# A change to a kernel

A Trainium2 kernel in raw Bass for eight cores. Each change is traced through the code before it is run; then its result is given, and at the end why.

## The inputs

From the reference program:

~~~python
kernel_name = 'mk_decoder_preln_d1_seqx_r8_e34ec3'
~~~

The reference program's inputs, by name, type and shape, before any split over the cores:

~~~text
x: float32 [16, 128, 256]
ctx_512: float32 [16, 128, 64]
L0_attn_W_qkv: float32 [256, 3072]
L0_attn_W_out: float32 [2048, 256]
L0_attn_s: float32 [1, 8, 4]
L0_xattn_Wq: float32 [2048, 256]
L0_xattn_w_kc_q: float32 [16, 128, 192]
L0_xattn_w_kc_kv: float32 [16, 128, 64]
L0_xattn_W_qr: float32 [16, 192, 64]
L0_xattn_W_kr: float32 [16, 64, 64]
L0_xattn_Wo: float32 [256, 2048]
L0_ffn_router_w: float32 [8, 256]
L0_ffn_norm_w: float32 [256]
L0_ffn_gate_w: float32 [8, 256, 128]
L0_ffn_up_w: float32 [8, 256, 128]
L0_ffn_down_w: float32 [8, 128, 256]
~~~

## The kernel

This version passes the check below. Parts that the changes do not touch are left out, as marked.

~~~python
import numpy as np
import concourse.bass as bass
from concourse import mybir
from contextlib import ExitStack
F32 = mybir.dt.float32
F32R = mybir.dt.float32r
I32 = mybir.dt.int32
ALU = mybir.AluOpType
ACT = mybir.ActivationFunctionType
AX = mybir.AxisListType
NCORES = 8
BATCHES = 16
NB = BATCHES // NCORES
P = 128
D = 256
DC = D // P
HD = 64
# ... lines 18 to 20 left out
SU, CU = 4, 2
SELF = NB * SU
UNITS = SELF + NB * CU
NSTAGE = 6
# ... lines 25 to 64 stand in the diff
def decoder_layer(nc, x, ctx, wqkv, wout, sink, wqr_t, wkr_t, wkcq_t, wq, wkckv, wo_t, router, norm_w,
                  experts, ident, mask, rope, rope_c, tri, out):
    with ExitStack() as stack:
        def sb(name, shape, dt=F32):
            return stack.enter_context(nc.sbuf_tensor(name, shape, dt))
        def sem(name):
            return stack.enter_context(nc.semaphore(name))
        def bank(name):
            return stack.enter_context(nc.psum_tensor(name, [P, 512], F32))
        def over(name, shape, dt, host, skip):
# ... lines 75 to 81 stand in the diff
        wout_sb = [sb(f"wout_{x}", [P, 16, D], F32R) for x in ("hi", "lo")]
        wqr_sb = sb("wqr_sb", [96, 2, 16, HD])
# ... lines 84 to 93 left out
        mask_sb = sb("mask_sb", [P, P])
# ... lines 95 to 100 stand in the diff
        router_f = sb("router_f", [P, DC, 8])
        router_w = [sb(f"router_w_{x}", [P, DC, 8], F32R) for x in ("hi", "lo")]
        tri_sb = sb("tri_sb", [P, 8, 8])
        X = sb("X", [P, NB, D])
# ... lines 105 to 111 stand in the diff
        ln_rs = [sb(f"ln_rs{part}", [P, NB, 2]) for part in range(3)]
        ln_also = [sb(f"ln_also{part}", [P, NB]) for part in range(3)]
# ... lines 114 to 128 stand in the diff
        table_keeper = sb("table_keeper", [P, 1])
        neg_peak, row_sum, inv_sum = [sb(name, [P, 4, 8]) for name in ("neg_peak", "row_sum", "inv_sum")]
        probs_t = [sb(f"probs_t{j}", [P, 512]) for j in range(2)]
        head_out = [[sb(f"head_out{i}_{x}", [P, 4, P], F32R) for x in ("hi", "lo")] for i in range(2)]
# ... lines 133 to 147 left out
        y_ps = bank("y_ps")
        ld_x, ld_const, ld_ident, ld_ctx = sem("ld_x"), sem("ld_const"), sem("ld_ident"), sem("ld_ctx")
        ld_rope = sem("ld_rope")
        ld_stage = [sem(f"ld_stage{i}") for i in range(NSTAGE)]
        ld_wkcq = [sem(f"ld_wkcq{v}") for v in range(2)]
        ld_wq = [sem(f"ld_wq{half}") for half in range(2)]
# ... lines 154 to 165 stand in the diff
        inv_ready, normed, last_normed = [sem(x) for x in ("inv_ready", "normed", "last_normed")]
        p_turned, p_t0_ready, p_t1_ready = sem("p_turned"), sem("p_t0_ready"), sem("p_t1_ready")
        pv_done, o_hi, o_ready, o_used = sem("pv_done"), sem("o_hi"), sem("o_ready"), sem("o_used")
        g_done, g_out, b_done, b_out = sem("fold_g_done"), sem("fold_g_out"), sem("fold_b_done"), sem("fold_b_out")
# ... lines 170 to 178 left out
        hidden_first, hidden_ready = sem("hidden_first"), sem("hidden_ready")
        h_turned, h_t_hi, h_t_ready = sem("h_turned"), sem("h_t_hi"), sem("h_t_ready")
        down_done, y_added = sem("down_done"), sem("y_added")
        def flat(t):
            return t[:].rearrange("p a b -> p (a b)")
        def landing(k):
            return stage[k % NSTAGE][:], (ld_stage[k % NSTAGE], 16 * (k // NSTAGE + 1))
        def split_place(k):
            if SPLIT_OUT <= k < SPLIT_FFN:
                return [flat(w)[:, (k - SPLIT_OUT) * 1024:(k - SPLIT_OUT + 1) * 1024] for w in wout_sb]
# ... lines 189 to 196 stand in the diff
        def proj_bank(*item):
            return proj_ps[BANKS.index(item) % 2]
        def wait_turn_bank(pe, *item):
            i = TURNS.index(item) - 2
            if i < 0:
                return
# ... lines 203 to 212 stand in the diff
                pe.wait_ge(p_t1_ready, which + 1)
            elif kind == "kv":
                pe.wait_ge(kv_ready, which + 1)
            else:
                pe.wait_ge(h_t_ready, which + 1)
        def wait_proj_bank(pe, *item):
            i = BANKS.index(item) - 2
# ... lines 220 to 229 stand in the diff
                pe.wait_ge(free, which + 1)
        def hidden_there(i):
            return (hidden_first, i + 1) if i < 2 else (hidden_ready, i - 1)
        def gate_bank(i):
            return proj_bank("gate", i) if i % 2 == 0 else score_ps[0]
        def up_bank(i):
# ... lines 236 to 247 stand in the diff
            return n == 0 or last_of_batch(n - 1)
        def scaled_here(part, b):
            return part == 1 and b == 0
# ... lines 251 to 258 left out
        def nothing():
            pass
        block = stack.enter_context(nc.Block())
# ... lines 262 to 279 stand in the diff
            load_chunk(2, wqkv[:, 2])
            for k in range(3, NPROJ):
# ... lines 282 to 286 left out
            sp.dma_start(ctx_sb[:], ctx.rearrange("b l d -> l b d")).then_inc(ld_ctx, 16)
            sp.dma_start(rope_c_sb[:], rope_c).then_inc(ld_ctx, 16)
            for dst, src in ((router_sb, router), (norm_sb, norm_w), (tri_sb, tri)):
# ... lines 290 to 302 stand in the diff
            sp.dma_start(wkckv_sb[:], wkckv).then_inc(ld_wkckv, 16)
# ... lines 304 to 310 left out
        def _(pe):
            def turn(dst, src):
                return nc.tensor.transpose(dst, src, ident_sb[:])
            def accumulate(ps, pairs, start, stop, left_lo, between=nothing, right_lo=None):
                for i, (left, right) in enumerate(pairs):
                    nc.tensor.matmul(ps, left[0], right[0], start=start and i == 0, stop=False)
                    if right_lo is None:
                        nc.tensor.matmul(ps, left[0], right[1], start=False, stop=False)
                if right_lo is not None:
                    pe.wait_ge(*right_lo)
                    for left, right in pairs:
                        nc.tensor.matmul(ps, left[0], right[1], start=False, stop=False)
                between()
                pe.wait_ge(*left_lo)
                for i, (left, right) in enumerate(pairs):
                    last = nc.tensor.matmul(ps, left[1], right[0], start=False, stop=stop and i == len(pairs) - 1)
                return last
            def turn_norm(k):
                pe.wait_ge(xn_ready, k + 1)
                if k < 2 * NB:
                    wait_turn_bank(pe, "ln", k)
                else:
                    pe.wait_ge(x_added, k - NB + 1)
                ps = norm_bank(k)
# ... lines 335 to 373 stand in the diff
                if n:
# ... lines 375 to 501 left out
            def logits(b):
                pe.wait_ge(xn_t_ready, 2 * NB + b + 1)
                pe.wait_ge(rw_ready, 4)
                accumulate(y_ps[:, 0:8],
                           [([t[:, c, :] for t in xn_t[b]], [w[:, c, :] for w in router_w]) for c in range(DC)],
                           True, True, (xn_t_ready, 2 * NB + b + 1)).then_inc(logit_done, 1)
            def experts_gate(b, half):
                i, cols = 2 * b + half, slice(half * 512, (half + 1) * 512)
# ... lines 510 to 516 stand in the diff
                else:
# ... lines 518 to 541 left out
            def experts_out(b, half, between=nothing):
# ... lines 543 to 548 left out
                accumulate((pv_ps, y_ps)[b][:, 0:D],
# ... lines 550 to 589 stand in the diff
                    turn_norm(2)
                if n == 9:
                    weigh_values(7)
                if n in (6, 8, 9):
# ... lines 594 to 601 stand in the diff
                    project_out(n - 3)
# ... lines 603 to 643 left out
        def _(dve):
# ... lines 645 to 673 left out
            def also(part, seqs):
                nc.vector.tensor_scalar(ln_also[part][:, seqs], ln_rs[part][:, seqs, 0], ALSO_TIMES[part], None,
                                        ALU.mult).then_inc(scale_ready, 1)
            def first_norms():
# ... lines 678 to 683 left out
                for b in range(NB):
# ... lines 685 to 691 stand in the diff
                dve.wait_ge(o_used, (SU * (i + 1)) if i < NB else SELF + CU * (i - NB + 1))
                nc.vector.tensor_tensor(X[:, b, :], y_ps[:, 0:D], X[:, b, :], ALU.add).then_inc(x_added, 1)
# ... lines 694 to 719 left out
            def steps_of(chain, count):
# ... lines 721 to 757 stand in the diff
                    dve.wait_ge(p_turned, 2 * (n - 3))
                b = batch_of(n)
# ... lines 760 to 766 stand in the diff
                    for i in range(4):
                        h = 4 * half + i
# ... lines 769 to 775 stand in the diff
# ... lines 776 to 798 left out
            def take_heads(n):
                dve.wait_ge(o_hi, n + 1)
                hi, lo = head_out[n % 2]
                low_half(flat(lo), pv_ps[:], flat(hi)).then_inc(o_ready, 1)
            def fold_b_out(v):
# ... lines 804 to 811 stand in the diff
                nc.vector.tensor_copy(fold_a[:, :, 2 * t:2 * t + 2, :],
                                      proj_bank("a", t)[:].rearrange("p (c i k) -> p c i k", c=DC, i=2))\
                    .then_inc(a_out, 1)
            def fold_n_out(t):
                dve.wait_ge(n_hi, t + 1)
                hi, lo = [flat(w)[:, t * 512:(t + 1) * 512] for w in fold_n]
# ... lines 818 to 827 left out
            def router(b):
# ... lines 829 to 841 left out
                own = r_log[:, :, None].to_broadcast([P, 8, 8])
                nc.vector.tensor_tensor(r_gt[:], other, own, ALU.is_gt)
                yield from step(nc.vector.tensor_tensor(r_eq[:], other, own, ALU.is_equal))
# ... lines 845 to 851 stand in the diff
# ... lines 852 to 883 left out
            def take_hidden(b, half):
                dve.wait_ge(h_t_hi, 2 * b + half + 1)
                hi, lo = hidden_t[half]
# ... lines 887 to 891 left out
# ... lines 892 to 910 stand in the diff
                if n and n != 7:
# ... lines 912 to 925 stand in the diff
# ... lines 926 to 964 left out
        def _(act):
# ... lines 966 to 1007 stand in the diff
                nc.scalar.activation(k_t[b][:, 0, :], turn_bank("kv", b)[:, 0:P], ACT.Copy).then_inc(kv_ready, 1)
# ... lines 1009 to 1059 left out
            def router_exp(b):
                act.wait_ge(r_arg_ready, b + 1)
# ... lines 1062 to 1068 stand in the diff
                                     scale=ln_also[2][:, b:b + 1]).then_inc(gate_tanh, 1)
# ... lines 1070 to 1082 left out
            def take_hidden(b, half):
# ... lines 1084 to 1086 left out
                    act.wait_ge(down_done, i - 1)
# ... lines 1088 to 1113 stand in the diff
                    if n >= 2 and n not in (3, 7, 9):
                        take_weights(n - 2)
                    if n == 9:
                        take_heads(7)
                        fold_n_out(2)
                    if n == 7:
                        take_latent_queries(1)
# ... lines 1121 to 1130 stand in the diff
                    take_weights(n - 2, both=True)
                if n == 7:
# ... lines 1133 to 1140 stand in the diff
                    fold_a_out(2)
# ... lines 1142 to 1177 left out
        def _(pool):
            def normalise(n):
                for half in range(halves_of(n)):
                    pool.wait_ge(inv_ready, parts_done(n, half))
                    heads = heads_in(n, half)
                    if n == UNITS - 1 and half == 1:
                        heads = slice(4, 6)
                    count = heads.stop - heads.start
# ... lines 1186 to 1201 stand in the diff
                nc.gpsimd.tensor_tensor(lo, landing(k)[0], hi.bitcast(F32), ALU.subtract)\
                    .then_inc(split_lo(k)[0], 1)
# ... lines 1204 to 1211 left out
            def rotate_latents():
# ... lines 1213 to 1220 left out
                for side in range(2):
                    nc.gpsimd.tensor_tensor(latents[:, :, side, 0:half], ctx_cos[:, :, 0:half], ctx_sb[:, :, half:HD],
                                            ALU.add)
# ... lines 1224 to 1240 stand in the diff
                    rotate_latents()
# ... lines 1242 to 1250 left out
    rope = np.stack([np.stack([cos, cos], 1), np.stack([-sin, sin], 1)], 1)
# ... lines 1252 to 1265 left out
    wqkv = banks.reshape(DC, P, NPROJ, 512).transpose(1, 2, 0, 3).reshape(P, NPROJ, 1024)
    wout = L0_attn_W_out.reshape(4, 2, 4, HD, D).transpose(0, 2, 1, 3, 4).reshape(2048, D)
    sink = L0_attn_s.reshape(4, 2, 4).transpose(0, 2, 1).reshape(32)
    rope, rope_c = _rope_tables()
# ... lines 1270 to 1295 left out
    split = {"x", "ctx"}
# ... lines 1297 to 1307 left out
~~~

## The check

Each version is built for the chip and then run in the instruction-level simulator with its race detector on. The run must end, and the outputs must be finite and agree with the reference within bounds. A version can fail by a data race, a semaphore race, a deadlock, NaN or inf, wrong values, a read of memory that it has not written, or a refusal by the build. The simulator fills memory that was never written with NaN and refuses most reads of bytes that still belong to an earlier tile.

## Change 1, to the kernel above

~~~diff
--- before.py
+++ after.py
@@ -25,40 +25,28 @@
 ROOT_MAGIC = 0x5f3759df
 ALSO_TIMES = [HD ** -0.5, -1.0, 0.5]
 RSTEPS = 8
-WARM = (0, 0)
-PROJ = ["k", "q0", "q1", "q2", "q3", "v"]
+PROJ = ["k", "q0", "v", "q1", "q2", "q3"]
 ROPED = ["k", "q0", "q1", "q2", "q3"]
-NPROJ, NROPE = len(PROJ), len(ROPED)
-ROPE_BUF = {"k": 0, "q0": 1, "q1": 2, "q2": 0, "q3": 2}
-ROPE_BEFORE = {"k": 3 - NROPE, "q0": 1 - NROPE, "q1": 4 - NROPE, "q2": 0, "q3": 2}
+NPROJ = len(PROJ)
+FIRST_PIECES = [("k", 0), ("k", 1), ("q0", 0), ("q0", 1), ("v", 0)]
+UNIT_PIECES = {0: [("q1", 0), ("q1", 1), ("v", 1)], 1: [("q2", 0), ("q2", 1)], 2: [("q3", 0), ("q3", 1)]}
+PIECES = FIRST_PIECES + [piece for u in range(3) for piece in UNIT_PIECES[u]]
+PARTNER = [row ^ 1 for row in range(32)]
 SPLIT_OUT, SPLIT_FFN, NSPLIT = 6, 10, 16
 EXPERT_ORDER = [4, 5, 0, 1, 2, 3]
 OUT_STEP = {1: 0, 2: 1, 3: 2, 4: 3}
 EXPERT_STEP = {5: [0], 6: [1], 7: [2], 8: [3], 10: [4, 5]}
-def self_inputs(n):
-    b, u = divmod(n, SU)
-    own = lambda *what: [(b, w) for w in what]
-    next_ = lambda *what: [(b + 1, w) for w in what if b + 1 < NB]
-    if n >= SELF:
-        return [], [], []
-    return [(own("q2", "q3") if b == 0 else own("q2"), own("q2"), own("q1")),
-            (own("v") if b == 0 else own("q3", "v"), own("q3"), own("q2")),
-            (next_("k", "q0"), next_("k", "q0"), own("q3")),
-            (next_("q1"), next_("q1"), next_("k", "q0"))][u]
-TURNS = [("ln", 0), ("k", 0), ("q0", 0)]
-BANKS = [("proj", 0, s) for s in range(3)]
+TURNS = [("ln", 0), ("ln", 1), ("rope", 0), ("rs", 0)]
+BANKS = [("proj", *piece) for piece in FIRST_PIECES]
 MID = {3: [("b", 0)], 5: [("at", 1)], 6: [("a", 1)], 7: [("a", 3)], 8: [("n", 0)], 9: [("n", 2)]}
 EARLY = {5: [("a", 0)], 6: [("at", 3)]}
 LATE = {1: [("g", 0)], 2: [("g", 1)], 3: [("b", 1)], 4: [("at", 0)], 5: [("at", 2)], 6: [("a", 2)],
         7: [("cq", 0), ("cq", 1)], 8: [("n", 1)]}
 for _n in range(10):
-    _made, _, _turned = self_inputs(_n)
-    _qk = [(_w, _b) for _b, _w in _turned] + ([("ln", 1)] if _n == 1 else [])
-    _weights = [("p0", _n - 2), ("p1", _n - 2)] if _n >= 2 else []
-    TURNS += _weights + _qk if _n == 3 else _qk + _weights
+    TURNS += [("p0", _n - 2), ("p1", _n - 2)] if _n >= 2 else []
     TURNS += {5: [("kv", 0)], 7: [("ln", 2)], 8: [("kv", 1)]}.get(_n, [])
-    _banks = [("proj", _b, PROJ.index(_w)) for _b, _w in _made]
-    BANKS += _banks[:1] + MID.get(_n, []) + EARLY.get(_n, []) + _banks[1:] + LATE.get(_n, [])
+    BANKS += [("proj", *_piece) for _piece in UNIT_PIECES.get(_n, [])]
+    BANKS += MID.get(_n, []) + EARLY.get(_n, []) + LATE.get(_n, [])
 TURNS += [("p0", 8), ("p1", 8), ("ln", 3), ("p0", 9), ("p1", 9), ("p0", 10), ("p1", 10), ("p0", 11), ("p1", 11),
           ("h", 0), ("h", 1), ("h", 2), ("h", 3)]
 BANKS += [("n", 3), ("cq", 3), ("gate", 0), ("up", 0), ("gate", 2), ("up", 2)]
@@ -75,7 +63,8 @@
             return nc.alloc_sbuf_tensor_at(name, shape, dt, offset=nc.lookup_mloc(host).addr + skip)
         stage = [sb(f"stage{i}", [P, 1024]) for i in range(NSTAGE)]
         big_w = [sb(f"big_w_{x}", [P, 6144], F32R) for x in ("hi", "lo")]
-        wqkv_sb = [w[:].rearrange("p (s c n) -> p s c n", s=NPROJ, c=DC) for w in big_w]
+        q_both = over("q_both", [P, SU, NB, 4, P], F32, "big_w_hi", 0)
+        paired_w = over("paired_w", [P, len(ROPED), DC, 4, 2, HD // 2, 2], F32, "big_w_lo", 0)
         gate_sb = [w[:, 0:2048].rearrange("p (c n) -> p c n", c=DC) for w in big_w]
         up_sb = [w[:, 2048:4096].rearrange("p (c n) -> p c n", c=DC) for w in big_w]
         down_sb = [w[:, 4096:6144].rearrange("p (e n) -> p e n", e=8) for w in big_w]
@@ -95,6 +84,8 @@
         no_mask = sb("no_mask", [P, P])
         sink_sb = sb("sink_sb", [P, 32])
         rope_sb = sb("rope_sb", [P, 2, 2, 16])
+        rope_w = sb("rope_w", [P, 2, 2, 32, 2])
+        rope_t = sb("rope_t", [P, 2, P])
         rope_c_sb = sb("rope_c_sb", [P, 2, HD])
         router_sb = sb("router_sb", [P, DC, 8])
         norm_sb = sb("norm_sb", [P, DC])
@@ -105,7 +96,7 @@
         xn_both = sb("xn", [P, 2, D])
         xn = [xn_both[:, i, :] for i in range(2)]
         xn_t = [[sb(f"xn_t{i}_{x}", [P, DC, P], F32R) for x in ("hi", "lo")] for i in range(2)]
-        xn_whole = sb("xn_whole", [P, DC, P])
+        xn_whole = sb("xn_whole", [P, DC, NB, P])
         xn_tf = [over(f"xn_tf{i}", [P, DC, P], F32, f"xn_t{i}_hi", 0) for i in range(2)]
         ln_st = sb("ln_st", [P, 6, 6])
         ln_mv = sb("ln_mv", [P, 6, 2])
@@ -114,15 +105,17 @@
         ln_square = sb("ln_square", [P, NB])
         ln_both = sb("ln_both", [P, NB])
         root = [sb(f"root_{x}", [P, NB]) for x in ("var", "half", "guess", "fix")]
-        q_t = [sb(f"q_t{i}", [P, 4, P]) for i in range(2)]
-        k_t = [sb(f"k_t{i}", [P, SU, P]) for i in range(2)]
+        k_both = sb("k_both", [P, NB, SU, P])
+        k_t = [k_both[:, b] for b in range(NB)]
+        latent_q = [sb(f"latent_q{i}", [P, 4, P]) for i in range(2)]
+        scaled_rope = sb("scaled_rope", [P, 2, NB, P])
+        partner = [sb(f"partner{i}", [P, 2, NB, P]) for i in range(2)]
+        rs_wide = partner[0][:, 0]
         v_n = [sb(f"v_n{i}", [P, 8, HD]) for i in range(2)]
         ctx_sb = sb("ctx_sb", [P, NB, HD])
         ctx_cos = sb("ctx_cos", [P, NB, HD])
         latents = sb("latents", [P, NB, 2, HD])
-        roped = [sb(f"roped{i}", [P, 8, 4, 16]) for i in range(3)]
-        fold_b = [over("fold_b0", [P, 512], F32, "xn", 0), over("fold_b1", [P, 512], F32, "roped1", 0)]
-        rot = [sb(f"rot{i}", [P, 2, 8, 2, 16]) for i in range(2)]
+        fold_b = [over("fold_b0", [P, 512], F32, "xn", 0), sb("fold_b1", [P, 512])]
         rows = [sb(f"probs{i}", [P, 8, P + 2]) for i in range(4)]
         probs = [r[:, :, 0:P] for r in rows]
         gate_keeper = sb("gate_keeper", [P, 8])
@@ -154,12 +147,16 @@
         ld_wqr, ld_wkr, ld_wo, ld_wkckv = [sem(f"ld_{x}") for x in ("wqr", "wkr", "wo", "wkckv")]
         ld_ffn = sem("ld_ffn")
         stored = sem("stored")
-        w_hi, qkv_lo, wout_lo, expert_lo = [sem(f"w_{x}") for x in ("hi", "qkv_lo", "wout_lo", "expert_lo")]
+        w_hi, wout_lo, expert_lo = [sem(f"w_{x}") for x in ("hi", "wout_lo", "expert_lo")]
         x_added, stats, norm_step, scale_ready = [sem(x) for x in ("x_added", "stats", "norm_step", "scale_ready")]
         xn_ready, ln_turned, xn_t_hi, xn_t_ready = sem("xn_ready"), sem("ln_turned"), sem("xn_t_hi"), sem("xn_t_ready")
         projected, v_out = sem("projected"), sem("v_out")
-        plain_out, rot_done, roped_done, qk_turned = sem("plain_out"), sem("rot_done"), sem("roped_done"), sem("qk_turned")
-        k_ready, q_ready = sem("k_ready"), sem("q_ready")
+        rope_plain, rope_laid, rope_turned, rope_turned_out = [
+            sem(x) for x in ("rope_plain", "rope_laid", "rope_turned", "rope_turned_out")]
+        rs_ready, rs_turned, rope_scaled = sem("rs_ready"), sem("rs_turned"), sem("rope_scaled")
+        paired, ld_first_half = sem("paired"), sem("ld_first_half")
+        swapped, cos_done = sem("swapped"), sem("cos_done")
+        sin_done, roped = [[sem(f"{x}{b}") for b in range(NB)] for x in ("sin_done", "roped")]
         zeroed = sem("zeroed")
         sink_ready = sem("sink_ready")
         scored, peaked, exped = sem("scored"), sem("peaked"), sem("exped")
@@ -189,8 +186,6 @@
             k = k if k < SPLIT_OUT else EXPERT_ORDER[k - SPLIT_FFN]
             return [w[:, k * 1024:(k + 1) * 1024] for w in big_w]
         def split_lo(k):
-            if k < SPLIT_OUT:
-                return qkv_lo, k + 1
             return (wout_lo, k - SPLIT_OUT + 1) if k < SPLIT_FFN else (expert_lo, k - SPLIT_FFN + 1)
         def turn_bank(*item):
             return turn_ps[TURNS.index(item) % 2]
@@ -203,10 +198,10 @@
             kind, which = TURNS[i]
             if kind == "ln":
                 pe.wait_ge(xn_t_ready, which + 1)
-            elif kind == "k":
-                pe.wait_ge(k_ready, which + 1)
-            elif kind[0] == "q":
-                pe.wait_ge(q_ready, SU * which + int(kind[1]) + 1)
+            elif kind == "rope":
+                pe.wait_ge(rope_turned_out, 1)
+            elif kind == "rs":
+                pe.wait_ge(rope_scaled, 1)
             elif kind == "p0":
                 pe.wait_ge(p_t0_ready, which + 1)
             elif kind == "p1":
@@ -220,10 +215,11 @@
             if i < 0:
                 return
             kind, which = BANKS[i][0], BANKS[i][-1]
-            if kind == "proj" and PROJ[which] == "v":
-                pe.wait_ge(v_out, BANKS[i][1] + 1)
+            if kind == "proj" and BANKS[i][1] == "v":
+                pe.wait_ge(v_out, which + 1)
             elif kind == "proj":
-                pe.wait_ge(rot_done, NROPE * BANKS[i][1] + which + 1)
+                pe.wait_ge(swapped, roped_piece(BANKS[i][1], which) + 1)
+                pe.wait_ge(cos_done, roped_piece(BANKS[i][1], which) + 1)
             else:
                 free = {"g": g_out, "b": b_out, "at": at_out, "a": a_out, "n": n_out, "cq": cq_ready,
                         "gate": silu_ready, "up": up_read}[kind]
@@ -236,12 +232,19 @@
             return proj_bank("up", i) if i % 2 == 0 else score_ps[1]
         def latent_query_bank(i):
             return score_ps[0] if i == CU else proj_bank("cq", i)
-        def proj_scale(b, what):
-            return ln_also[0][:, b:b + 1] if what[0] == "q" else ln_rs[0][:, b, 0:1]
+        def pairings(what, half):
+            return half + 1 if what == "k" else ROPED.index(what) + 2
+        def roped_piece(what, half):
+            return 2 * ROPED.index(what) + half
+        def piece_number(what, which):
+            return PIECES.index((what, which)) + 1
+        def roped_into(what, half):
+            into = k_both if what == "k" else q_both[:, int(what[1])]
+            return into[:, :, 2 * half:2 * half + 2, :].rearrange("p b m t -> p m b t")
         def norm_bank(k):
             return turn_bank("ln", k)[:, 0:D] if k < 2 * NB else y_ps[:, D:2 * D]
         def queries_of(n):
-            return q_t[n % 2]
+            return q_both[:, n % SU, n // SU] if n < SELF else latent_q[n % 2]
         def last_of_batch(n):
             return n in (SU - 1, SELF - 1, SELF + CU - 1, UNITS - 1)
         def first_of_batch(n):
@@ -262,18 +265,22 @@
         @block.sync
         def _(sp):
             def load_chunk(k, src):
-                if k >= NSTAGE:
+                if NSTAGE <= k < NSTAGE + NPROJ:
+                    what = PROJ[k - NSTAGE]
+                    sp.wait_ge(*((projected, piece_number("v", 1)) if what == "v" else (paired, pairings(what, 1))))
+                elif k >= NSTAGE:
                     sp.wait_ge(*split_lo(k - NSTAGE))
-                    if k - NSTAGE < NPROJ:
-                        sp.wait_ge(projected, k - NSTAGE + 1)
                 place, (loaded, _) = landing(k)
                 sp.dma_start(place, src).then_inc(loaded, 16)
             def load_expert(i):
                 load_chunk(SPLIT_FFN + i, experts[:, EXPERT_ORDER[i]])
             sp.dma_start(X[:], x.rearrange("b s d -> s b d")).then_inc(ld_x, 16)
+            sp.dma_start(rope_sb[:], rope).then_inc(ld_rope, 16)
             sp.dma_start(ident_sb[:], ident).then_inc(ld_ident, 16)
-            load_chunk(0, wqkv[:, 0])
-            sp.dma_start(rope_sb[:], rope).then_inc(ld_rope, 16)
+            halves = [w.rearrange("p (c h n) -> p h c n", c=DC, h=2) for w in (landing(0)[0], wqkv[:, 0])]
+            for half in range(2):
+                sp.dma_start(halves[0][:, half], halves[1][:, half])\
+                    .then_inc((ld_first_half, ld_stage[0])[half], 16)
             load_chunk(1, wqkv[:, 1])
             sp.dma_start(mask_sb[:], mask).then_inc(ld_const, 16)
             sp.dma_start(sink_sb[:], sink.partition_broadcast(P)).then_inc(ld_const, 16)
@@ -290,13 +297,12 @@
                 sp.dma_start(dst[:], src).then_inc(ld_ffn, 16)
             for k in range(3):
                 load_chunk(SPLIT_OUT + k, wout[:, k])
-            sp.wait_ge(projected, NPROJ + PROJ.index("q0") + 1)
+            sp.wait_ge(projected, piece_number("q3", 1))
             sp.dma_start(wq_sb[:, 0:8], wq[:, 0:8]).then_inc(ld_wq[0], 16)
             load_chunk(SPLIT_OUT + 3, wout[:, 3])
             sp.wait_ge(g_done, 2)
             sp.dma_start(wo_sb[:], wo_t).then_inc(ld_wo, 16)
             load_expert(0)
-            sp.wait_ge(projected, NPROJ + PROJ.index("q2") + 1)
             sp.dma_start(wq_sb[:, 8:16], wq[:, 8:16]).then_inc(ld_wq[1], 16)
             load_expert(1)
             sp.wait_ge(b_done, 2)
@@ -335,39 +341,52 @@
                 for c in range(DC):
                     last = turn(ps[:, c * P:(c + 1) * P], xn[k % 2][:, c * P:(c + 1) * P])
                 last.then_inc(ln_turned, 1)
-            def project(b, what):
+            def turn_rope():
+                pe.wait_ge(rope_laid, 2)
+                wait_turn_bank(pe, "rope", 0)
+                for x in range(2):
+                    last = turn(turn_bank("rope", 0)[:, x * P:(x + 1) * P],
+                                rope_w[:, x].rearrange("p j e a -> p (j e a)"))
+                last.then_inc(rope_turned, 1)
+            def turn_scales():
+                pe.wait_ge(rs_ready, 1)
+                wait_turn_bank(pe, "rs", 0)
+                for b in range(NB):
+                    last = turn(turn_bank("rs", 0)[:, b * P:(b + 1) * P], rs_wide[:, b, :])
+                last.then_inc(rs_turned, 1)
+            def project(what, half, between=nothing):
                 seq = PROJ.index(what)
-                wait_proj_bank(pe, "proj", b, seq)
-                if b == 0:
-                    pe.wait_ge(xn_t_ready, 1)
-                    place, loaded = landing(seq)
-                    pe.wait_ge(*loaded)
-                    chunk = place.rearrange("p (c n) -> p c n", c=DC)
+                wait_proj_bank(pe, "proj", what, half)
+                pe.wait_ge(paired, pairings(what, half))
+                chunk = paired_w[:, ROPED.index(what)].rearrange("p c m j e a -> p c m (j e a)")
+                for m in range(2):
                     for c in range(DC):
-                        last = nc.tensor.matmul(proj_bank("proj", b, seq)[:], xn_whole[:, c, :], chunk[:, c, :],
+                        last = nc.tensor.matmul(proj_bank("proj", what, half)[:, m * NB * P:(m + 1) * NB * P],
+                                                chunk[:, c, 2 * half + m],
+                                                xn_whole[:, c].rearrange("p b t -> p (b t)"),
                                                 start=c == 0, stop=c == DC - 1)
-                    last.then_inc(projected, 1)
-                    return
-                if seq == 0:
-                    pe.wait_ge(xn_t_hi, b)
-                pe.wait_ge(w_hi, seq + 1)
-                accumulate(proj_bank("proj", b, seq)[:],
-                           [([t[:, c, :] for t in xn_t[b]], [w[:, seq, c, :] for w in wqkv_sb]) for c in range(DC)],
-                           True, True, (xn_t_ready, b + 1), right_lo=split_lo(seq)).then_inc(projected, 1)
-            def turn_qk(b, what):
-                pe.wait_ge(roped_done, b * NROPE + ROPED.index(what) + 1)
-                wait_turn_bank(pe, what, b)
-                ps = turn_bank(what, b)
-                src = roped[ROPE_BUF[what]][:].rearrange("p a b c -> p (a b c)")
-                for m in range(4):
-                    last = turn(ps[:, m * P:(m + 1) * P], src[:, m * P:(m + 1) * P])
-                last.then_inc(qk_turned, 1)
+                    if m == 0:
+                        between()
+                last.then_inc(projected, 1)
+            def project_values(b):
+                seq = PROJ.index("v")
+                wait_proj_bank(pe, "proj", "v", b)
+                place, loaded = landing(seq)
+                pe.wait_ge(*loaded)
+                chunk = place.rearrange("p (c n) -> p c n", c=DC)
+                for c in range(DC):
+                    last = nc.tensor.matmul(proj_bank("proj", "v", b)[:], xn_whole[:, c, b, :], chunk[:, c, :],
+                                            start=c == 0, stop=c == DC - 1)
+                last.then_inc(projected, 1)
+            def make(what, which):
+                if what == "v":
+                    project_values(which)
+                else:
+                    project(what, which)
             def scores(n):
                 b, u = batch_of(n), n % SU if n < SELF else 0
                 if n < SELF:
-                    pe.wait_ge(q_ready, n + 1)
-                    if u == 0:
-                        pe.wait_ge(k_ready, b + 1)
+                    pe.wait_ge(roped[b], roped_piece(f"q{u}", 1) + 1)
                 else:
                     pe.wait_ge(cq_ready, n - SELF + 1)
                     pe.wait_ge(kv_ready, b + 1)
@@ -510,7 +529,7 @@
                 if i == 0:
                     pe.wait_ge(expert_lo, 4)
                 if half == 0:
-                    pe.wait_ge(xn_t_hi, NB + b)
+                    pe.wait_ge(xn_t_hi, b + 1)
                     wait_proj_bank(pe, "gate", i)
                 elif b == 0:
                     pe.wait_ge(peaked, 2 * UNITS)
@@ -550,40 +569,28 @@
                            [([t[:, e, :] for t in hidden_t[half]], [w[:, 4 * half + e, :] for w in down_sb])
                             for e in range(4)],
                            half == 0, half == 1, (h_t_ready, 2 * b + half + 1), between).then_inc(down_done, 1)
-            def keep_busy(count):
-                for _ in range(count):
-                    nc.tensor.matmul(y_ps[:, 0:P], no_mask[:], no_mask[:], start=True, stop=True)
-            pe.wait_ge(zeroed, 1)
-            keep_busy(WARM[0])
             pe.wait_ge(ld_ident, 16)
-            turn_norm(0)
-            keep_busy(WARM[1])
-            project(0, "k")
-            project(0, "q0")
-            turn_qk(0, "k")
-            project(0, "q1")
-            turn_qk(0, "q0")
+            for b in range(NB):
+                turn_norm(b)
+            turn_rope()
+            pe.wait_ge(xn_t_ready, NB)
+            for what, which in FIRST_PIECES:
+                if (what, which) == ("k", 0):
+                    project(what, which, turn_scales)
+                else:
+                    make(what, which)
             for n in range(10):
-                made, _, turned = self_inputs(n)
                 scores(n)
                 if n == 8:
                     project_out(4)
-                for b, what in turned if n != 3 else ():
-                    turn_qk(b, what)
-                if n == 1:
-                    turn_norm(1)
                 if n >= 3:
                     weigh_values(n - 3)
-                for b, what in made[:1] if n != 3 else ():
-                    project(b, what)
+                for what, which in UNIT_PIECES.get(n, []):
+                    make(what, which)
                 if n >= 2:
                     turn_weights(n - 2, MID.get(n, ()) if n < 9 else ())
                 if n == 9:
                     fold_outputs(2)
-                for b, what in turned if n == 3 else ():
-                    turn_qk(b, what)
-                for b, what in made if n == 3 else ():
-                    project(b, what)
                 for piece, i in EARLY.get(n, ()):
                     fill[piece](i)
                 if n == 7:
@@ -594,8 +601,6 @@
                     project_out(n - 3)
                 if n == 8:
                     turn_latents(1)
-                for b, what in made[1:]:
-                    project(b, what)
                 for piece, i in LATE.get(n, ()):
                     fill[piece](i)
                 if n in (3, 4, 5):
@@ -685,7 +690,7 @@
                     center_tokens(b, b)
                 yield from then(nc.vector.tensor_scalar(root[0][:], ln_mv[:, 0:NB, 1], LN_EPS, None, ALU.add))
                 yield from inverse_root(ln_rs[0][:, :, 0], NB)
-                also(0, slice(0, NB))
+                nc.vector.tensor_copy(rs_wide, ln_rs[0][:, :, 0:1].to_broadcast([P, NB, P])).then_inc(rs_ready, 1)
             def residual_and_norm(i):
                 b, part = i % NB, 1 + i // NB
                 k = NB + i
@@ -721,37 +726,40 @@
                 return [lambda: next(chain, None)] * count
             def low_half(dst, whole, hi):
                 return nc.vector.tensor_tensor(dst, whole, hi.bitcast(F32), ALU.subtract)
-            def split(k):
-                dve.wait_ge(w_hi, k + 1)
-                hi, lo = split_place(k)
-                low_half(lo, landing(k)[0], hi).then_inc(split_lo(k)[0], 1)
             def take_tokens(k, hi_too=False):
                 hi, lo = xn_t[k % 2]
                 if hi_too:
                     dve.wait_ge(ln_turned, k + 1)
                     nc.vector.tensor_copy(flat(hi), norm_bank(k)).then_inc(xn_t_hi, 1)
-                dve.wait_ge(xn_t_hi, k if k < NB else k - NB)
+                dve.wait_ge(xn_t_hi, k - 2 * NB + 1)
                 low_half(flat(lo), norm_bank(k), flat(hi)).then_inc(xn_t_ready, 1)
-            def rotate(b, what):
-                r, seq = ROPED.index(what), PROJ.index(what)
-                i = b * NROPE + r
-                src = proj_bank("proj", b, seq)[:].rearrange("p (h t a d) -> p h t a d", t=2, a=2, d=16)[:, :, :, 0, :]
-                dve.wait_ge(plain_out, i + 1)
+            def scale_rope():
+                dve.wait_ge(rope_turned_out, 1)
+                dve.wait_ge(rs_turned, 1)
+                scales = turn_bank("rs", 0)[:, 0:NB * P].rearrange("p (b t) -> p b t", b=NB)
+                nc.vector.tensor_tensor(scaled_rope[:], scales[:, None].to_broadcast([P, 2, NB, P]),
+                                        rope_t[:, :, None].to_broadcast([P, 2, NB, P]), ALU.mult)\
+                    .then_inc(rope_scaled, 1)
+            def rope_piece(what, half):
+                i = roped_piece(what, half)
+                bank = proj_bank("proj", what, half)[:].rearrange("p (m b t) -> p m b t", m=2, b=NB)
+                swap, into = partner[i % 2], roped_into(what, half)
+                dve.wait_ge(projected, piece_number(what, half))
+                if i == 0:
+                    dve.wait_ge(rope_scaled, 1)
                 if i >= 2:
-                    dve.wait_ge(roped_done, i - 1)
-                for x in range(2):
-                    last = nc.vector.scalar_tensor_tensor(
-                        out=rot[i % 2][:, x], in0=src, scalar=proj_scale(b, what),
-                        in1=rope_sb[:, x][:, None].to_broadcast([P, 8, 2, 16]), op0=ALU.mult, op1=ALU.mult)
-                last.then_inc(rot_done, 1)
-            def add_rotated(b, what):
-                i = b * NROPE + ROPED.index(what)
-                dve.wait_ge(rot_done, i + 1)
-                dst = roped[ROPE_BUF[what]][:].rearrange("p h (t a) d -> p h t a d", a=2)[:, :, :, 0, :]
-                for t in range(2):
-                    last = nc.vector.tensor_tensor(dst[:, :, t, :], rot[i % 2][:, 0, :, t, :],
-                                                   rot[i % 2][:, 1, :, 1 - t, :], ALU.add)
-                last.then_inc(roped_done, 1)
+                    for b in range(NB):
+                        dve.wait_ge(roped[b], i - 1)
+                nc.vector.stream_shuffle(swap[:], bank, PARTNER).then_inc(swapped, 1)
+                nc.vector.tensor_tensor(into, bank, scaled_rope[:, 0][:, None].to_broadcast([P, 2, NB, P]), ALU.mult)\
+                    .then_inc(cos_done, 1)
+                dve.wait_ge(swapped, i + 1)
+                nc.vector.tensor_tensor(swap[:, :, 0], swap[:, :, 0],
+                                        scaled_rope[:, 1, 0][:, None].to_broadcast([P, 2, P]), ALU.mult)\
+                    .then_inc(sin_done[0], 1)
+                dve.wait_ge(cos_done, i + 1)
+                dve.wait_ge(sin_done[0], i + 1)
+                nc.vector.tensor_tensor(into[:, :, 0], into[:, :, 0], swap[:, :, 0], ALU.add).then_inc(roped[0], 1)
             def peaks(n, others=(), middle=()):
                 buf, u, masked = n % 4, n % SU, n < SELF
                 if n >= 4:
@@ -760,7 +768,7 @@
                 if masked:
                     dve.wait_ge(sink_ready, SU)
                 elif not scaled_here(1, b):
-                    dve.wait_ge(scale_ready, b + 2)
+                    dve.wait_ge(scale_ready, b + 1)
                 for half in range(2):
                     dve.wait_ge(scored, 2 * n + half + 1)
                     nc.vector.memset(gate_keeper[:, 2 * buf + half:2 * buf + half + 1], 0.0)
@@ -769,7 +777,7 @@
                         last = nc.vector.tensor_tensor_reduce(
                             out=rows[buf][:, h, 1:P + 1], in0=score_ps[half][:, i * P:(i + 1) * P],
                             in1=(mask_sb if masked else no_mask)[:],
-                            scale=-1.0 if masked or scaled_here(1, b) else ln_also[1][:, b:b + 1],
+                            scale=-HD ** -0.5 if masked else -1.0 if scaled_here(1, b) else ln_also[1][:, b:b + 1],
                             scalar=rows[buf][:, h, P + 1:P + 2] if masked else -MASKED,
                             op0=ALU.add, op1=ALU.min, accum_out=neg_peak[:, buf, h:h + 1])
                         if i == 3:
@@ -804,8 +812,6 @@
                 dve.wait_ge(b_done, v + 1)
                 if v == 0:
                     dve.wait_ge(ln_turned, NB)
-                else:
-                    dve.wait_ge(qk_turned, NROPE + ROPED.index("q0") + 1)
                 nc.vector.tensor_copy(fold_b[v][:], proj_bank("b", v)[:]).then_inc(b_out, 1)
             def fold_a_out(t):
                 dve.wait_ge(a_done, t + 1)
@@ -845,7 +851,7 @@
                 yield from step(nc.vector.tensor_tensor(r_eq[:], r_eq[:], tri_sb[:], ALU.mult))
                 yield from step(nc.vector.tensor_tensor(r_gt[:], r_gt[:], r_eq[:], ALU.add))
                 yield from step(nc.vector.reduce_sum(r_rank[:], r_gt[:], AX.X))
-                dve.wait_ge(scale_ready, NB + b + 2)
+                dve.wait_ge(scale_ready, NB + b + 1)
                 nc.vector.tensor_scalar(r_arg[:], r_log[:], r_max[:], ln_both[:, b:b + 1], ALU.subtract, ALU.mult)\
                     .then_inc(r_arg_ready, 1)
                 yield
@@ -892,19 +898,13 @@
             dve.wait_ge(zeroed, 1)
             dve.wait_ge(ld_x, 16)
             weave(first_norms())
-            dve.wait_ge(ld_rope, 16)
-            split(0)
-            rotate(0, "k")
-            add_rotated(0, "k")
-            rotate(0, "q0")
-            add_rotated(0, "q0")
-            split(1)
-            rotate(0, "q1")
-            split(2)
+            scale_rope()
+            for what, half in FIRST_PIECES:
+                if what != "v":
+                    rope_piece(what, half)
             dve.wait_ge(ld_const, 16 * 2)
             fold_out = {"b": fold_b_out, "a": fold_a_out, "n": fold_n_out}
             for n in range(10):
-                _, rotated, _ = self_inputs(n)
                 peaks(n, middle=[lambda: take_heads(6)] if n == 9 else ())
                 if n >= 4 and n not in (7, 9):
                     take_heads(n - 3)
@@ -912,14 +912,11 @@
                     inverse_sums(n - 1)
                 if n == 3:
                     take_heads(0)
-                if n == 1:
-                    take_tokens(1)
+                for what, half in UNIT_PIECES.get(n, []):
+                    if what != "v":
+                        rope_piece(what, half)
                 if n >= 2 and n not in (3, 7, 9):
                     take_weights(n - 2)
-                for b, what in rotated:
-                    rotate(b, what)
-                if n < 3:
-                    split(3 + n)
                 if n == 3:
                     router_weights()
                 if n == 9:
@@ -966,42 +963,31 @@
             def split(k):
                 place, loaded = landing(k)
                 act.wait_ge(*loaded)
-                if k >= SPLIT_FFN:
-                    act.wait_ge(projected, NB * NPROJ)
+                if k >= SPLIT_FFN and EXPERT_ORDER[k - SPLIT_FFN] < SU:
+                    act.wait_ge(scored, 2 * (SU + EXPERT_ORDER[k - SPLIT_FFN] + 1))
                 nc.scalar.activation(split_place(k)[0], place, ACT.Copy).then_inc(w_hi, 1)
             def take_tokens(k):
                 act.wait_ge(ln_turned, k + 1)
-                if k == 0 or NB <= k < 2 * NB:
-                    nc.scalar.activation(flat(xn_tf[k % 2] if k else xn_whole), norm_bank(k), ACT.Copy)\
+                if k < 2 * NB:
+                    nc.scalar.activation(xn_tf[k % 2][:] if k >= NB else xn_whole[:, :, k, :],
+                                         norm_bank(k).rearrange("p (c t) -> p c t", c=DC), ACT.Copy)\
                         .then_inc(xn_t_ready, 1)
                 else:
                     nc.scalar.activation(flat(xn_t[k % 2][0]), norm_bank(k), ACT.Copy)\
                         .then_inc(xn_t_hi, 1)
-            def take_plain(b, what):
-                seq = PROJ.index(what)
-                act.wait_ge(projected, b * NPROJ + seq + 1)
-                act.wait_ge(scale_ready, 1)
-                ps = proj_bank("proj", b, seq)
-                scale = proj_scale(b, what)
-                if what == "v":
-                    nc.scalar.activation(v_n[b][:].rearrange("p a b -> p (a b)"), ps[:], ACT.Copy, scale=scale)\
-                        .then_inc(v_out, 1)
-                    return
-                if b * NROPE + ROPE_BEFORE[what] >= 0:
-                    act.wait_ge(qk_turned, b * NROPE + ROPE_BEFORE[what] + 1)
-                dst = roped[ROPE_BUF[what]][:].rearrange("p h (t a) d -> p h t a d", a=2)[:, :, :, 1, :]
-                src = ps[:].rearrange("p (h t a d) -> p h t a d", t=2, a=2, d=16)[:, :, :, 1, :]
-                nc.scalar.activation(dst, src, ACT.Copy, scale=scale).then_inc(plain_out, 1)
-            def take_qk(b, what):
-                act.wait_ge(qk_turned, b * NROPE + ROPED.index(what) + 1)
-                ps = turn_bank(what, b)
-                if what == "k":
-                    nc.scalar.activation(flat(k_t[b]), ps[:], ACT.Copy).then_inc(k_ready, 1)
-                else:
-                    n = b * SU + int(what[1])
-                    if n >= 2:
-                        act.wait_ge(scored, 2 * n - 2)
-                    nc.scalar.activation(flat(q_t[n % 2]), ps[:], ACT.Copy).then_inc(q_ready, 1)
+            def pair_dims(what, halves=(slice(0, 4),)):
+                place, loaded = landing(PROJ.index(what))
+                for heads in halves:
+                    act.wait_ge(*(loaded if heads.stop == 4 else (ld_first_half, 16)))
+                    for c in range(DC) if len(halves) == 2 else (slice(0, DC),):
+                        src = place.rearrange("p (c m j a e) -> p c m j e a", c=DC, m=4, j=2, a=2)[:, c, heads]
+                        last = nc.scalar.activation(paired_w[:, ROPED.index(what), c, heads], src, ACT.Copy)
+                    last.then_inc(paired, 1)
+            def take_values(b):
+                act.wait_ge(projected, piece_number("v", b))
+                act.wait_ge(rs_ready, 1)
+                nc.scalar.activation(v_n[b][:].rearrange("p a b -> p (a b)"), proj_bank("proj", "v", b)[:], ACT.Copy,
+                                     scale=ln_rs[0][:, b, 0:1]).then_inc(v_out, 1)
             def take_latents(b):
                 act.wait_ge(kv_turned, b + 1)
                 act.wait_ge(scored, 2 * SU * (b + 1))
@@ -1062,7 +1048,7 @@
                 nc.scalar.activation(r_exp[:], r_arg[:], ACT.Exp).then_inc(r_exped, 1)
             def gate_tanhs(b, half):
                 act.wait_ge(gate_done, 2 * b + half + 1)
-                act.wait_ge(scale_ready, NB + b + 2)
+                act.wait_ge(scale_ready, NB + b + 1)
                 if b:
                     act.wait_ge(silu_ready, 2 * b + half - 1)
                 nc.scalar.activation(gate_t[half], gate_bank(2 * b + half)[:], ACT.Tanh,
@@ -1088,26 +1074,21 @@
                 nc.scalar.activation(flat(hidden_t[half][0]), turn_bank("h", i)[:], ACT.Copy).then_inc(h_t_hi, 1)
             act.wait_ge(zeroed, 1)
             nc.scalar.activation(table_keeper[:], no_mask[:, 0:1], ACT.Exp)
-            take_tokens(0)
-            split(0)
-            take_plain(0, "k")
-            split(1)
-            take_plain(0, "q0")
-            take_qk(0, "k")
-            split(2)
-            take_plain(0, "q1")
-            take_qk(0, "q0")
-            split(3)
+            for k in range(NB):
+                take_tokens(k)
+            act.wait_ge(rope_turned, 1)
+            nc.scalar.activation(flat(rope_t), turn_bank("rope", 0)[:, 0:2 * P], ACT.Copy).then_inc(rope_turned_out, 1)
+            pair_dims("k", (slice(0, 2), slice(2, 4)))
+            pair_dims("q0")
+            take_values(0)
+            pair_dims("q1")
             fold_out = {"g": fold_g_out, "at": fold_at_out, "n": fold_n_out}
             for n in range(10):
-                made, _, turned = self_inputs(n)
                 def between():
-                    for b, what in turned if n == 3 else ():
-                        take_qk(b, what)
-                    for b, what in made[:1]:
-                        take_plain(b, what)
-                    if n in (0, 1):
-                        split(4 + n)
+                    if n == 0:
+                        take_values(1)
+                    if n < 2:
+                        pair_dims(f"q{n + 2}")
                     for piece, i in MID.get(n, ()):
                         if piece == "at":
                             fold_at_out(i)
@@ -1121,10 +1102,6 @@
                     for piece, i in EARLY.get(n, ()):
                         if piece == "at":
                             fold_at_out(i)
-                for b, what in turned if n != 3 else ():
-                    take_qk(b, what)
-                if n == 1:
-                    take_tokens(1)
                 if n >= 3:
                     take_heads(n - 3)
                 if n in (3, 7, 9):
@@ -1133,8 +1110,6 @@
                     take_tokens(2)
                     take_latent_queries(0)
                 exponentials(n, between)
-                for b, what in made[1:]:
-                    take_plain(b, what)
                 if n in (5, 8):
                     take_latents(n // 8)
                 if n == 6:
@@ -1186,16 +1161,18 @@
                     nc.gpsimd.tensor_tensor(probs[n % 4][:, heads, :], probs[n % 4][:, heads, :],
                                             inv_sum[:, n % 4, heads][:, :, None].to_broadcast([P, count, P]), ALU.mult)\
                         .then_inc(normed, 1)
-            def add_rotated(b, what):
-                i = b * NROPE + ROPED.index(what)
-                pool.wait_ge(rot_done, i + 1)
-                dst = roped[ROPE_BUF[what]][:].rearrange("p h (t a) d -> p h t a d", a=2)[:, :, :, 0, :]
-                for t in range(2):
-                    last = nc.gpsimd.tensor_tensor(dst[:, :, t, :], rot[i % 2][:, 0, :, t, :],
-                                                   rot[i % 2][:, 1, :, 1 - t, :], ALU.add)
-                last.then_inc(roped_done, 1)
+            def rope_piece(what, half):
+                i = roped_piece(what, half)
+                swap, into = partner[i % 2], roped_into(what, half)
+                pool.wait_ge(swapped, i + 1)
+                nc.gpsimd.tensor_tensor(swap[:, :, 1], swap[:, :, 1],
+                                        scaled_rope[:, 1, 1][:, None].to_broadcast([P, 2, P]), ALU.mult)\
+                    .then_inc(sin_done[1], 1)
+                pool.wait_ge(cos_done, i + 1)
+                pool.wait_ge(sin_done[1], i + 1)
+                nc.gpsimd.tensor_tensor(into[:, :, 1], into[:, :, 1], swap[:, :, 1], ALU.add).then_inc(roped[1], 1)
             def split(k):
-                pool.wait_ge(w_hi, k + 1)
+                pool.wait_ge(w_hi, k - SPLIT_OUT + 1)
                 if k >= SPLIT_FFN and EXPERT_ORDER[k - SPLIT_FFN] < 4:
                     pool.wait_ge(at_done, 4)
                 hi, lo = split_place(k)
@@ -1224,17 +1201,26 @@
                     last = nc.gpsimd.tensor_tensor(latents[:, :, side, half:HD], ctx_cos[:, :, half:HD],
                                                    ctx_sb[:, :, 0:half], ALU.add)
                 last.then_inc(kv_copied, 1)
+            for x in range(2):
+                nc.gpsimd.memset(rope_w[:, x], 1.0 - x).then_inc(rope_plain, 1)
             nc.gpsimd.memset(no_mask[:], 0.0).then_inc(zeroed, 1)
+            pool.wait_ge(rope_plain, 2)
+            pool.wait_ge(ld_rope, 16)
+            for a in range(2):
+                nc.gpsimd.tensor_copy(rope_w[:, :, :, 0:16, a],
+                                      rope_sb[:, :, 1 - a][:, :, None].to_broadcast([P, 2, 2, 16])).then_inc(rope_laid, 1)
             pool.wait_ge(ld_const, 16 * 2)
             for u in range(SU):
                 place_sinks(u)
-            pool.wait_ge(roped_done, 2)
-            add_rotated(0, "q1")
+            for what, half in FIRST_PIECES:
+                if what != "v":
+                    rope_piece(what, half)
             for n in range(12):
                 if n:
                     normalise(n - 1)
-                for b, what in self_inputs(n)[1]:
-                    add_rotated(b, what)
+                for what, half in UNIT_PIECES.get(n, []):
+                    if what != "v":
+                        rope_piece(what, half)
                 if n in OUT_STEP:
                     split(SPLIT_OUT + OUT_STEP[n])
                 if n == 4:
~~~

### Trace

1. Hunks in order.
   - Constants: `WARM`, `self_inputs` and the `ROPE_*` tables go. `PROJ` is reordered, and `FIRST_PIECES`, `UNIT_PIECES` and `PIECES` come. `TURNS` and `BANKS` are rebuilt.
   - Buffers: `q_both` lies over `big_w_hi`, `paired_w` over `big_w_lo`. New are `rope_w`, `rope_t`, `k_both`, `latent_q`, `scaled_rope`, `partner`, `rs_wide` (inside `partner[0]`) and an own `fold_b1`. `xn_whole` gains NB; `roped` and `rot` buffers go.
   - Semaphores: `qkv_lo`, `plain_out`, `rot_done`, `roped_done`, `k_ready`, `q_ready` and `qk_turned` go; `paired`, `ld_first_half`, `swapped`, `cos_done`, `sin_done[b]`, `roped[b]` and the rope/rs ones come.
   - Helpers and SP: new bank waits, chunk 0 in two halves, new reload waits.
   - PE: turns tables and scales, projects transposed.
   - DVE: `rs_wide`, `scale_rope`, `rope_piece`, counts for `scale_ready` and `xn_t_hi`, peak scale.
   - ACT: `pair_dims`, `take_values`, expert wait.
   - Pool: `rope_w` setup, batch 1 roping, `w_hi` count.

2. Are the overlays large enough and free? `q_both` is 4·2·4·128 = 4096 floats of 6144; unit u holds columns 1024u to 1024u+1023. `paired_w` is 5·2·4·128 = 5120 floats; q3 holds 4096..5119. Expert 4 writes 4096..5119 in both halves. In hi, q_both ends below it. In lo it hits q3's weights, but its load follows `sp.wait_ge(projected, piece_number("q3", 1))`, which is 12, the last piece. ACT waits that load and Pool waits `w_hi`, so every read of `paired_w` precedes.

3. Expert e < 4 hi overwrites q unit e of both batches. `scored, 2 * (SU + e + 1)` is 10 for e = 0: units 0..4 scored, and unit 4 is batch 1's last reader. For e = 3 it is 16, unit 7. ACT meets these at n = 7, at n = 8 and after its loop, after those scores. Both conditions hold. The removed middle SP wait before the second `wq_sb` half is subsumed by the earlier 12.

4. Startup transposes. TURNS 0..3 are ln0, ln1, rope, rs on banks 0,1,0,1. Rope waits `xn_t_ready` 1; rs waits 2. ACT copies tokens 0 and 1, then waits `rope_turned`, matching PE. `turn_rope` needs `rope_laid` 2; Pool's two copies follow `rope_plain` 2 and `ld_rope`. The scale turn sits between m = 0 and m = 1 of ("k",0), in another bank. p0 and p1 of unit 0 wait `rope_turned_out` and `rope_scaled`. No conflict.

5. Accumulation: both m groups of one projection bank use start. The Trainium skill's PSUM page says the flag clears bits of the whole bank and no data; group 0 is finished when group 1 starts, and `projected` rises after both.

6. Does the table hold the old rotation? Old out[t] = src[t]·cos + src[1−t]·rope[1,1−t]. New columns `(c m j a e)` with a the 32-offset become row 64j+2e+a, so the partner is row^1. `rope_w[..., a]` takes `rope_sb[:, :, 1 - a]`, giving rope[1,1−a]. Rows e ≥ 16 keep 1 and 0 from `memset(..., 1.0 - x)`. q and k share the row permutation, so dot products agree.

7. Scaling: q formerly carried rs/8; now both carry rs, and `scale=-HD ** -0.5` gives the 1/8 in `rows`. The sink column is not scaled by it. The mask, if scaled, shrinks eightfold; the definition of `MASKED` is left out. The exponent lines are left out but read `rows` as before in meaning.

8. `rs_wide` aliases `partner[0]`. Piece 0's shuffle overwrites it after `rope_scaled`, which follows `rs_turned`. The RAW from `inverse_root` is where `also(0)` stood, reading the same `ln_rs[0]`; the helper's last wait is not printed.

9. `rope_piece` hazards. i = 0: the shuffle waits `projected` 1; the cosine product writes `into`; the sine product waits `swapped` 1; the add waits `cos_done` and `sin_done[0]`. Pool touches only index 1 of batch, in SBUF, with its own waits. i = 2 reuses `partner[0]` and waits `roped[b]` ≥ 1 for both; i = 9 waits ≥ 8. Every same-engine RAW has its semaphore. GpSimd has no PSUM operand, and each DVE instruction has at most one PSUM input.

10. Projection banks by index: k0,k1,q00,q01,v0 (0..4), q10,q11,v1 (5..7), q20,q21,g0 (8..10), q30,q31,g1 (11..13), b0 (14). q11 waits `v_out` 1, from ACT before the loop. v1 waits `swapped` and `cos_done` 5, from DVE after peaks(0). q21 waits `v_out` 2. q31 waits `g_out` 1, due from ACT's unit 1; that exact place is left out. PE program order follows the list.

11. Deadlock? ACT at n = 0 waits `projected` 8, which needs DVE's q10 rope, which needs Pool's first four pieces; Pool reaches these after `ld_const`. At n = 2, DVE's i = 8 waits `roped[1]` 7, from Pool's q20, which sits behind normalise(0). That needs `inverse_sums(0)`, issued by DVE at n = 1 before the roping. At n = 1 Pool reaches q20 before `split(6)`. No cycle appears. `paired` runs 1,2,3,4,5,6 in ACT's order, matching `pairings`.

12. Stage reloads: chunk 6 waits `paired` 2, 7 waits 3, 8 waits `projected` 8 (v's second read), 9 waits 4, 10 waits 5, 11 waits 6. Chunk 0's halves split each c by 256 columns, exactly m 0..1 and 2..3; `ld_first_half` and `ld_stage[0]` each get 16.

13. Shifted counts: without `also(0)`, `scale_ready` thresholds drop by one in all three printed places. `xn_t_hi` now counts only k = 4, 5, so 1 and 2 fit `b + 1` and `k - 2 * NB + 1`. `xn_t_ready` still reaches 2 after the first norms. `w_hi` loses six increments, and Pool subtracts six. Whether any omitted line waits on `w_hi` cannot be seen.

14. Operands. `pair_dims` for k has source strides m 128, j 64, e 1, a 32; m and j merge, leaving three free dims. For full heads c, m and j merge to 16 of stride 64. The split-k case goes per c, which avoids a fourth dim. Scores read `k_t[b]` and `queries_of(n)` after `roped[b]` ≥ 4 for q0, which includes k's two pieces. ACT's later write of `k_t[b][:, 0, :]` waits `scored` 8(b+1).

15. Space: added 2 + 4 + 2 + 1 + 1 + 1 = 11 KiB per partition, removed 6 + 4 = 10 KiB. Growth is 1 KiB; the total cannot be formed.

16. Weighing: no printed line gives a fault. The riskiest new access is the expert hi write over `q_both`, closed by `act.wait_ge(scored, 2 * (SU + ... + 1))`. Next is the lo write over `paired_w`, closed by SP's wait for 12 pieces. Remaining risk lies in the builder's view of the many-dimensional patterns and of the shuffle from PSUM, and in omitted waits. The forecast is a pass.

Verdict before the run: it passes the check (chance of passing: 78 in 100).

### Result

The version passed the check. It also gave the right result on a Trainium2 chip.

## Why change 1 passed

A near version failed with a semaphore race:

~~~text
SemaphoreRace: Activation (I-1696) waits for semaphore $105 ld_stage0 >= 16, which can be met by SP (I-72) (incremented it to 16) and also by SP (I-73) (incremented it to 32): on hardware the wait may pass after either.
~~~

From that version to this one:

~~~diff
--- before.py
+++ after.py
@@ -155,5 +155,5 @@
             sem(x) for x in ("rope_plain", "rope_laid", "rope_turned", "rope_turned_out")]
         rs_ready, rs_turned, rope_scaled = sem("rs_ready"), sem("rs_turned"), sem("rope_scaled")
-        paired = sem("paired")
+        paired, ld_first_half = sem("paired"), sem("ld_first_half")
         swapped, cos_done = sem("swapped"), sem("cos_done")
         sin_done, roped = [[sem(f"{x}{b}") for b in range(NB)] for x in ("sin_done", "roped")]
@@ -180,5 +180,5 @@
             return t[:].rearrange("p a b -> p (a b)")
         def landing(k):
-            return stage[k % NSTAGE][:], (ld_stage[k % NSTAGE], 16 * (k // NSTAGE + 1 + (k % NSTAGE == 0)))
+            return stage[k % NSTAGE][:], (ld_stage[k % NSTAGE], 16 * (k // NSTAGE + 1))
         def split_place(k):
             if SPLIT_OUT <= k < SPLIT_FFN:
@@ -280,5 +280,6 @@
             halves = [w.rearrange("p (c h n) -> p h c n", c=DC, h=2) for w in (landing(0)[0], wqkv[:, 0])]
             for half in range(2):
-                sp.dma_start(halves[0][:, half], halves[1][:, half]).then_inc(ld_stage[0], 16)
+                sp.dma_start(halves[0][:, half], halves[1][:, half])\
+                    .then_inc((ld_first_half, ld_stage[0])[half], 16)
             load_chunk(1, wqkv[:, 1])
             sp.dma_start(mask_sb[:], mask).then_inc(ld_const, 16)
@@ -976,7 +977,7 @@
                         .then_inc(xn_t_hi, 1)
             def pair_dims(what, halves=(slice(0, 4),)):
-                place, (loaded, count) = landing(PROJ.index(what))
-                for half, heads in enumerate(halves):
-                    act.wait_ge(loaded, count if half == len(halves) - 1 else 16)
+                place, loaded = landing(PROJ.index(what))
+                for heads in halves:
+                    act.wait_ge(*(loaded if heads.stop == 4 else (ld_first_half, 16)))
                     for c in range(DC) if len(halves) == 2 else (slice(0, DC),):
                         src = place.rearrange("p (c m j a e) -> p c m j e a", c=DC, m=4, j=2, a=2)[:, c, heads]
~~~

The easiest place to break is chunk 0. It is loaded by two DMAs, so that ACT can pair heads 0 and 1 before the rest lands.

The near version put both DMAs on `ld_stage[0]` and let ACT wait for 16. Its message says that this wait, I-1696, can be met by SP I-72 (to 16) or by SP I-73 (to 32). The count therefore did not say which half was in SBUF.

The Trainium skill gives the hardware side. A DMA's increment arrives in parts as its engines finish, and two DMAs in flight on one semaphore can fill each other's count. ACT could then copy heads whose bytes had not landed. That corruption was not run.

The passing version gives half 0 its own semaphore, `(ld_first_half, ld_stage[0])[half]`. ACT waits with `loaded if heads.stop == 4 else (ld_first_half, 16)`. Each count of 16 then has one source, and `landing` drops its extra 16 for stage 0.

The next increment of `ld_stage[0]`, from chunk 6, cannot mix in either. SP first waits for `paired` 2, which ACT reaches only after both half waits.

The overlays hold as well. Expert writes over the q units wait for `scored`, and the first expert load follows `projected` 12.

The trace in hindsight. Steps 2, 3 and 12 carry the pass. Step 12 recorded that `ld_first_half` and `ld_stage[0]` "each get 16", but did not say that one shared semaphore would make ACT's wait ambiguous, and it did not trace ACT's two waits.

Step 11 is false where it says DVE's q10 rope "needs Pool's first four pieces". That piece is i = 4 and waits `roped[b]` for i − 1 = 3, so three pieces suffice.

Steps 7, 8, 10 and 13 leaned partly on lines left out: `MASKED`, the last wait of `inverse_root`, the place of `g_out`, and other `w_hi` waits. The pass settles these doubts for the checked run, along with the builder's acceptance of the patterns and of the shuffle from PSUM.

To carry over. When one load is split into two DMAs so that a consumer can start on the first part, check that each increment which a partial wait does not count is ordered after that wait or after the increments it counts, or goes to another semaphore, and that the slot's next load waits for both uses.
